# A change to a kernel

A Trainium2 kernel in raw Bass. Each change is traced through the code before it is run; then its result is given, and at the end why.

## The inputs

From the reference program:

~~~python
kernel_name = 'mk_adj_resnorm_d4_adj_r2_2b5698'
~~~

The reference program's inputs, by name, type and shape:

~~~text
x: float32 [2048, 64]
adj: float32 [2048, 2048]
L0_gnn_theta: float32 [2]
L0_gnn_W: float32 [64, 64]
L0_gnn_b: float32 [64]
L1_gnn_t: float32 [1]
L2_gnn_W: float32 [128, 64]
L2_gnn_b: float32 [64]
L3_gnn_weight: float32 [64, 64]
~~~

## The kernel

This version passes the check below. Parts that the changes do not touch are left out, as marked.

~~~python
from contextlib import ExitStack
import concourse.bass as bass
from concourse import mybir
ALU = mybir.AluOpType
ACT = mybir.ActivationFunctionType
AX = mybir.AxisListType
F32 = mybir.dt.float32
F16 = mybir.dt.float16
U32 = mybir.dt.uint32
P = 128
A_SCALE = 2.0 ** 12
R_SCALE = 2.0 ** 14
V_SCALE = 2.0 ** 10
EPS = 1e-5
HI, LO = 0, 1
def wait_apart(eng, sem, value):
    if not isinstance(value, int):
        value = eng.to_reg(value)
        eng.wait_ge(sem, 1)
    eng.wait_ge(sem, value)
class Steps:
    def __init__(self, eng, sem):
        self.eng, self.sem, self.base, self.n = eng, sem, 0, 0
    def done(self, ins):
        ins.then_inc(self.sem, 1)
# ... lines 26 to 28 left out
    def link(self, ins):
        self.done(ins)
        self.settle()
# ... lines 32 to 42 left out
def graph_layers(nc, xT, x, adj, adjT, tables, theta, w0T, b0, w2, b2, w3, xw_dram, r_dram, out):
    N, F = x.shape
    KB = N // P
    CW = 512
    CH = N // CW
    DIAG = CW // P
    TOP = 4
    UNIT = 4
    LISTED = UNIT * P
    LAG = 2
    GB = 4
    NG = KB // GB
    FAR = 4096.0
    with ExitStack() as ctx:
        def sb(name, shape, dt):
            return ctx.enter_context(nc.sbuf_tensor(name, shape, dt))
        def sem(name):
            return ctx.enter_context(nc.semaphore(name))
# ... lines 61 to 63 left out
        g_bc = sb("g_bc", [P, N], F32)
        listed_f = sb("listed_f", [P, UNIT, P], F32)
        listed = sb("listed", [P, UNIT, 2, P], F16)
        xb = sb("xb", [P, KB, F], F32)
        x1 = sb("x1", [P, KB, F], F32)
        x1_pair = sb("x1_pair", [P, KB, 2, F], F16)
        node16 = sb("node16", [P, KB], F16)
        list_r = sb("list_r", [P, KB * KB], U32)
        list_at = sb("list_at", [P, KB * KB], U32)
        pick_r = sb("pick_r", [P, UNIT], U32)
        pick_at = sb("pick_at", [P, UNIT], U32)
        more_units = sb("more_units", [P, 1], U32)
        gathered = sb("gathered", [P, TOP, F], F32)
        y0 = sb("y0", [P, F], F32)
        ident = sb("ident", [P, P], F32)
        ident16 = sb("ident16", [P, P], F16)
        ones16 = sb("ones16", [P, P], F16)
        w2_s = sb("w2_s", [P, 2, 2 * F], F32)
        w3_s = sb("w3_s", [P, 2, F], F32)
        bias2 = sb("bias2", [P, F], F32)
# ... lines 84 to 95 left out
        d2 = sb("d2", [P, KB], F32)
        dinv2 = sb("dinv2", [P, KB], F32)
# ... lines 98 to 104 left out
        best = sb("best", [P, 8], F32)
        next_best = sb("next_best", [P, 8], F32)
        next_idx = sb("next_idx", [P, 8], U32)
        gather_idx = sb("gather_idx", [P, TOP], U32)
        stats = sb("stats", [P, GB, 6], F32)
        moments = sb("moments", [P, 2, GB, 2], F32)
        sd = sb("sd", [P, 2, GB], F32)
        rs = sb("rs", [P, 2, GB], F32)
        shift = sb("shift", [P, 2, GB], F32)
        red = sb("red", [P, GB], F32)
# ... lines 115 to 120 stand in the diff
        rows = [flat(slots[:, u]).bitcast(F32) for u in range(2)]
        nat = [slots[:, 2 + u] for u in range(2)]
        r_out = [slots[:, UNIT], row[:, :].bitcast(F16).rearrange("p (u n) -> p u n", u=2)]
        xT_s = g_bc[0:F, :]
        t0_diag, own_t = listed_f[:, 2, :], listed_f[:, 3, :]
        tri, iota16 = listed[:, 0, HI, :], listed[:, 0, LO, :]
        w0_s = x1_pair[0:F, 0:2, :, :].rearrange("p a b f -> p (a b f)")[:, 0:2 * F].bitcast(F32)
# ... lines 128 to 133 stand in the diff
        tables_s = g_bc[:, 0:NT]
        tri_f, iota_f = tables_s[:, 0:P], tables_s[:, P:2 * P]
        base_f, node_f = tables_s[:, 2 * P:2 * P + KB * KB], tables_s[:, 2 * P + KB * KB:NT]
        lower_w, upper_w = 3 * HALF * P // 2, 3 * HALF * KB // 2
        lower = row[:, 0:lower_w].bitcast(F16).rearrange("p (h k c) -> p h k c", h=3, c=P)
        upper = row[:, lower_w:lower_w + upper_w].bitcast(F16).rearrange("p (h k c) -> p h k c", h=3, c=KB)
        at_tab = [NT]
        def tab(width):
            at_tab[0] += width
            return g_bc[:, at_tab[0] - width:at_tab[0]]
# ... lines 144 to 147 left out
        number_f = tab(KB * KB)
        assert at_tab[0] <= N
        place_f = listed_f[:, 0:2, :].rearrange("p b c -> p (b c)")
# ... lines 151 to 155 left out
        def carve_nodes():
            return carve(KB * F).rearrange("p (k f) -> p k f", f=F)
        x2, x3, x1_part = carve_nodes(), carve_nodes(), carve_nodes()
        u_top, u_bot, z_part = carve_nodes(), carve_nodes(), carve_nodes()
        pair2 = carve(KB * F).bitcast(F16).rearrange("p (k u f) -> p k u f", u=2, f=F)
        pair3 = carve(KB * F).bitcast(F16).rearrange("p (k u f) -> p k u f", u=2, f=F)
        ta = carve(GB * F).rearrange("p (k f) -> p k f", f=F)
        tb = carve(GB * F).rearrange("p (k f) -> p k f", f=F)
        x_t = [carve(GB * F) for _ in range(2)]
# ... lines 165 to 194 left out
        onehot_used = sem("onehot_used")
        units_ready = sem("units_ready")
        lists_ready = sem("lists_ready")
        r_loaded = [sem(f"r_loaded{b}") for b in range(UNIT)]
        listed_loaded = [sem(f"listed_loaded{b}") for b in range(UNIT)]
        listed_hi = sem("listed_hi")
        listed_ready = sem("listed_ready")
        slot_used = [sem(f"slot_used{b}") for b in range(UNIT - 1)]
# ... lines 203 to 206 left out
        row_used = sem("row_used")
        moments_ready = sem("moments_ready")
        sd_ready = sem("sd_ready")
        root_in = sem("root_in")
        root_out = sem("root_out")
        vec_ready = sem("vec_ready")
        mv_ready = sem("mv_ready")
        gdiag_ready = sem("gdiag_ready")
        gbank_ready = sem("gbank_ready")
        g_ready = sem("g_ready")
        idx_ready = sem("idx_ready")
        rows_gathered = sem("rows_gathered")
        x1_ready = sem("x1_ready")
        acc_ready = sem("acc_ready")
        x_ready = sem("x_ready")
        xt_ready = sem("xt_ready")
        xt_copied = sem("xt_copied")
        u_ready = sem("u_ready")
        u_evac = sem("u_evac")
# ... lines 226 to 230 left out
        dve_step = sem("dve_step")
        late_step = sem("late_step")
        def a_block(part, k, i):
            return at[:, part, k, bass.ts(i, P)]
# ... lines 235 to 239 left out
        def unit_count(eng):
            eng.wait_ge(units_ready, 1)
            return eng.value_load(more_units[0:1, 0:1], min_val=0, max_val=(KB - 1 + UNIT - 1) // UNIT - 1)
        block = ctx.enter_context(nc.Block())
        @block.sync
        def _(sp):
            sp.dma_start(rows[0], adj[0:P, :]).then_inc(rows_loaded[0], 16)
            sp.dma_start(th[:, :], theta.partition_broadcast(P)).then_inc(const_loaded, 16)
            sp.dma_start(rows[1], adj[P:2 * P, :]).then_inc(rows_loaded[1], 16)
# ... lines 249 to 252 left out
            def row_block(r, u, following=True):
                sp.wait_ge(r_ready, r + 1)
                if following:
                    sp.dma_start(rows[u], adj[bass.ds((r + 2) * P, P), :]).then_inc(rows_loaded[u], 16)
                sp.dma_start(r_dram[bass.ds(r * P, P), :], r_out[u].rearrange("p u n -> p (u n)")) \
# ... lines 258 to 261 left out
            sp.dma_start(xw_dram.rearrange("(k p) f -> p k f", p=P), xw_s).then_inc(xw_stored, 16)
# ... lines 263 to 265 left out
            for half in range(2):
                sp.dma_start(w2_s[half * F:half * F + F, half, :], w2).then_inc(const_loaded, 16)
                sp.dma_start(w3_s[half * F:half * F + F, half, :], w3).then_inc(const_loaded, 16)
# ... lines 269 to 275 left out
            own = slots[:, UNIT].rearrange("p u n -> p (u n)")
            sp.dma_start(own, r_dram[0:P, :]).then_inc(own_loaded, 16)
            with sp.Fori(1, KB) as i:
                sp.wait_ge(own_used, i)
                sp.dma_start(own, r_dram[bass.ds(i * P, P), :]).then_inc(own_loaded, 16)
# ... lines 281 to 287 left out
        def _(pool):
            nc.gpsimd.memset(ones16[:, :], 1.0).then_inc(pool_step, 1)
            pool.wait_ge(pool_step, 1)
            nc.gpsimd.affine_select(out=ident[:, :], in_=ones16[:, :], compare_op=ALU.is_equal, fill=0.0, base=0,
# ... lines 292 to 295 left out
            nc.gpsimd.memset(w3_s[:, :, :], 0.0).then_inc(w_zeroed, 1)
            pool.wait_ge(tables_loaded, 16)
            nc.gpsimd.tensor_copy(tri, tri_f).then_inc(tables_copied, 1)
            nc.gpsimd.tensor_copy(iota16, iota_f).then_inc(tables_copied, 1)
# ... lines 300 to 306 stand in the diff
                    if not first:
                        pool.wait_ge(listed_ready, v * UNIT + (b + 1 - UNIT))
                    nc.gpsimd.tensor_copy(pick_at[:, b:b + 1], list_at[:, bass.ds(slot0 + b, 1)]) \
                        .then_inc(pool_step, 1)
                    wait_apart(pool, pool_step, v * (2 * UNIT) + (2 * b + 3))
                    pool.indirect_dma_start(
# ... lines 313 to 318 stand in the diff
                        else:
                            pool.wait_ge(tile_ready, v * CH)
                    nc.gpsimd.tensor_copy(pick_r[:, b:b + 1], list_r[:, bass.ds(slot0 + b, 1)]) \
                        .then_inc(pool_step, 1)
                    wait_apart(pool, pool_step, v * (2 * UNIT) + (2 * b + 4))
                    pool.indirect_dma_start(
# ... lines 325 to 336 stand in the diff
            for u in range(2):
                pool.wait_ge(r_stored[u], 16 * KB // 2)
            pool.wait_ge(tp_ready[3], KB)
            gather_unit(0)
# ... lines 341 to 350 stand in the diff
            nc.scalar.activation(t01[:, :], th[:, :], ACT.Exp, scale=-1.0).then_inc(exp_done, 1)
            def row_block(r, u, turn):
                late = not (isinstance(r, int) and r < 2)
                act.wait_ge(rows_loaded[u], 16 * turn + 16)
                if late:
# ... lines 356 to 367 stand in the diff
                act.wait_ge(tp_ready[t], r + 1)
                half = t % 2 * KB // 2
                nc.scalar.copy(at[:, t // 2, half:half + KB // 2, bass.ds(r * P, P)],
                               banks[t][:, :].bitcast(F16).rearrange("p (k c) -> p k c", c=P)).then_inc(tp_evac[t], 1)
            row_block(0, 0, 0)
            row_block(1, 1, 0)
            for h in range(2):
                act.wait_ge(xw_ready, h + 1)
                nc.scalar.copy(xw_s[:, h * KB // 2:(h + 1) * KB // 2, :],
                               XW[h][:, :].rearrange("p (k f) -> p k f", f=F)).then_inc(xw_copied, 1)
# ... lines 378 to 380 left out
            act.wait_ge(root_in, 1)
            nc.scalar.activation(droot[:, :], u_s[:, :], ACT.Sqrt).then_inc(root_out, 1)
            more = unit_count(act)
            units, total = more + 1, more * KB + KB
            nc.scalar.copy(sd[:, 1, 0:1], eps_s[:, 0:1]).then_inc(tile_evac, CH)
# ... lines 386 to 391 stand in the diff
                    for k in range(HALF):
                        nc.scalar.activation(lower[:, n % 3, k, :], iota16, ACT.Square,
                                             bias=pos_f[:, n * HALF + k:n * HALF + k + 1]).then_inc(act_step, 1)
                    act_steps += HALF
# ... lines 396 to 407 stand in the diff
                        act.wait_ge(slot_used[b], v)
                    else:
                        act.wait_ge(tile_ready, v * CH)
                act.wait_ge(listed_loaded[b], v * 16 + 16)
                nc.scalar.activation(listed[:, b, HI, :], listed_f[:, b, :], ACT.Copy, scale=A_SCALE) \
                    .then_inc(listed_hi, 1)
            def evacuate_row(v):
                if not (isinstance(v, int) and v == 0):
                    act.wait_ge(row_used, v)
                for c in range(CH):
                    act.wait_ge(tile_ready, v * CH + (c + 1))
                    nc.scalar.copy(row[:, bass.ts(c, CW)], banks[c][:, :]).then_inc(tile_evac, 1)
            def unit(v, after_first=True):
                for b in range(UNIT - 1):
                    split_listed(v + 1, b)
                evacuate_row(v)
                split_listed(v + 1, UNIT - 1)
                if after_first:
                    deviation0(v - 1)
            def deviation0(v):
                act.wait_ge(moments_ready, v + 1)
                nc.scalar.activation(sd[:, 0, 0:1], moments[:, 0, 0, 1:2], ACT.Sqrt, bias=eps_s[:, 0:1]) \
# ... lines 430 to 435 stand in the diff
            deviation0(more * KB + (KB - 2))
            deviation0(more * KB + (KB - 1))
            roots = [2]
            def root(out_ap, in_ap, bias_ap=0.0):
                roots[0] += 1
                act.wait_ge(root_in, roots[0])
                nc.scalar.activation(out_ap, in_ap, ACT.Sqrt, bias=bias_ap).then_inc(root_out, 1)
            def deviation(n):
                root(sd[:, n % 2, :], moments[:, n % 2, :, 1], eps_s[:, 0:1])
            def turn_features(n):
                act.wait_ge(xt_ready, n + 1)
                nc.scalar.copy(x_t[n % 2], banks[2 * (n % 2)][:, 0:GB * F]).then_inc(xt_copied, 1)
            def evacuate_features(n, parts):
                act.wait_ge(u_ready, n + 1)
                g, width = n % NG, F * len(parts)
                u = banks[2 * (n % 2) + 1][:, 0:GB * width].rearrange("p (k f) -> p k f", f=width)
                for at_f, dst in parts:
                    nc.scalar.copy(dst[:, g * GB:g * GB + GB, :], u[:, :, at_f:at_f + F]).then_inc(u_evac, 1)
            deviation(0)
            for g in range(NG):
# ... lines 456 to 458 left out
                evacuate_features(g, [(F, u_bot), (0, u_top)])
# ... lines 460 to 466 left out
            def last_norm(g):
                act.wait_ge(shift_ready, g + 1)
                n = (2 * NG + g) % 2
                for b in range(GB // 2, GB):
                    ins = nc.scalar.activation(x4[:, g * GB + b, :], [ta, tb][n][:, b, :], ACT.Identity,
                                               bias=shift[:, n, b:b + 1], scale=rs[:, n, b:b + 1])
                ins.then_inc(out_act, 1)
# ... lines 474 to 479 left out
        def _(dve):
# ... lines 481 to 483 left out
            def row_block(r, u, turn):
# ... lines 485 to 489 left out
                nc.vector.scalar_tensor_tensor(nat[u][:, LO, :], rows[u], A_SCALE, nat[u][:, HI, :],
                                               ALU.mult, ALU.subtract).then_inc(lo_ready, 1)
# ... lines 492 to 500 left out
                nc.vector.tensor_tensor(r_out[u][:, LO, own], own_t, r_out[u][:, HI, own],
                                        ALU.subtract).then_inc(r_ready, 1)
                dve.wait_ge(r_ready, r + 1)
            def evacuate(r, t):
                dve.wait_ge(tp_ready[t], r + 1)
                nc.vector.tensor_copy(at[:, t // 2, KB // 2:KB, bass.ds(r * P, P)],
                                      banks[t][:, :].bitcast(F16).rearrange("p (k c) -> p k c", c=P)) \
                    .then_inc(tp_evac[t], 1)
# ... lines 509 to 524 left out
            def root(value):
                value.then_inc(root_in, 1)
                roots[0] += 1
            def wait_root():
                dve.wait_ge(root_out, roots[0])
            def split_vec():
                link(nc.vector.tensor_scalar(vec[:, :], vec[:, :], V_SCALE, None, ALU.mult))
                link(nc.vector.tensor_copy(vec16[:, :, HI], vec[:, :]))
                nc.vector.tensor_tensor(vec16[:, :, LO], vec[:, :], vec16[:, :, HI], ALU.subtract) \
                    .then_inc(vec_ready, 1)
            def matvec_out(n):
                dve.wait_ge(mv_ready, n + 1)
                link(nc.vector.tensor_copy(mv_s[:, :, :], VEC[:, 0:2 * KB].rearrange("p (k t) -> p k t", t=2)))
                link(nc.vector.tensor_tensor(vec[:, :], mv_s[:, :, 0], mv_s[:, :, 1], ALU.add))
                link(nc.vector.tensor_scalar(vec[:, :], vec[:, :], 1.0 / (A_SCALE * V_SCALE), None, ALU.mult))
            root(nc.vector.tensor_scalar(u_s[:, :], d_scaled[:, :], 1.0 / A_SCALE, None, ALU.mult))
            dve.wait_ge(root_in, 1)
            link(nc.vector.tensor_scalar(rdeg[:, :], u_s[:, :], 1.0, 1.0, ALU.add, ALU.max))
# ... lines 543 to 552 left out
            nc.vector.tensor_scalar(pos_f, flags16, -FAR, FAR, ALU.mult, ALU.add).then_inc(tables_ready, 1)
            dve.wait_ge(tables_ready, 1)
            dve.wait_ge(pos_ready, 1)
            link(nc.vector.tensor_tensor(pos_f, pos_f, POS[:, 0:KB * KB], ALU.add))
            link(nc.vector.tensor_reduce(u_s[:, :], COUNTS[:, 0:KB * KB].rearrange("p (r k) -> p r k", k=KB),
                                         AX.X, ALU.add))
            link(nc.vector.tensor_reduce(red[:, 0:1], u_s[:, :], AX.X, ALU.max))
            link(nc.vector.tensor_scalar(red[:, 1:2], red[:, 0:1], float(LISTED), None, ALU.is_gt))
            for n in range(2, (KB - 1 + UNIT - 1) // UNIT):
                link(nc.vector.tensor_scalar(red[:, 2:3], red[:, 0:1], float(LISTED * n), None, ALU.is_gt))
                link(nc.vector.tensor_tensor(red[:, 1:2], red[:, 1:2], red[:, 2:3], ALU.add))
            nc.vector.tensor_copy(more_units[:, :], red[:, 1:2]).then_inc(units_ready, 1)
            link(nc.vector.tensor_scalar(place_f, pos_f, 1.0 / P, -0.498, ALU.mult, ALU.add))
            link(nc.vector.tensor_scalar(place_f, place_f, 1.5 * 2.0 ** 23, None, ALU.add))
            link(nc.vector.tensor_scalar(place_f, place_f, -1.5 * 2.0 ** 23, None, ALU.add))
            link(nc.vector.scalar_tensor_tensor(lower16, place_f, -float(P), pos_f, ALU.mult, ALU.add))
            def evacuate_lists(half):
                dve.wait_ge(onehot_used, KB * (half + 1))
                cols = slice(half * KB * HALF, (half + 1) * KB * HALF)
                link(nc.vector.tensor_scalar(number_f[:, cols], LISTS[:, cols], 0.0, node_f[:, 0:1],
                                             ALU.is_equal, ALU.mult))
                link(nc.vector.tensor_tensor(number_f[:, cols], number_f[:, cols], LISTS[:, cols], ALU.add))
                link(nc.vector.tensor_scalar(list_r[:, cols], number_f[:, cols], -1.0, None, ALU.add))
                nc.vector.tensor_tensor(list_at[:, cols], LISTS[:, cols], base_f[:, cols], ALU.add) \
                    .then_inc(lists_ready, 1)
            def onehots(n):
                h, buf, cols = n % 2, n % 3, slice(n * HALF, n * HALF + HALF)
                if n >= 3:
                    dve.wait_ge(onehot_used, n - 2)
                link(nc.vector.tensor_tensor(upper[:, buf], iota16[:, 0:KB].unsqueeze(1).to_broadcast([P, HALF, KB]),
                                             upper16[:, cols].unsqueeze(2).to_broadcast([P, HALF, KB]),
                                             ALU.is_equal))
                ins = nc.vector.tensor_tensor(upper[:, buf], upper[:, buf],
                                              node16[:, h * HALF:h * HALF + HALF].unsqueeze(2)
                                              .to_broadcast([P, HALF, KB]), ALU.mult)
                if not by_act(n):
                    step.done(ins)
                    ins = nc.vector.tensor_tensor(lower[:, buf], iota16.unsqueeze(1).to_broadcast([P, HALF, P]),
                                                  lower16[:, cols].unsqueeze(2).to_broadcast([P, HALF, P]),
                                                  ALU.is_equal)
                ins.then_inc(onehot_dve, 1)
# ... lines 594 to 609 stand in the diff
            root(nc.vector.scalar_tensor_tensor(d2[:, :], vec[:, :], t01[:, 1:2], d2[:, :], ALU.mult, ALU.add))
            wait_root()
            link(nc.vector.reciprocal(dinv2[:, :], dinv2[:, :]))
            link(nc.vector.tensor_tensor(g_col[:, :], dinv[:, :], dinv2[:, :], ALU.mult))
            step.done(nc.vector.tensor_scalar(g_out[:, :], g_col[:, :], 1.0 / (A_SCALE * R_SCALE), None, ALU.mult))
            link(nc.vector.scalar_tensor_tensor(q_col[:, :], dinv2[:, :], A_SCALE * R_SCALE, droot[:, :],
                                                ALU.mult, ALU.mult))
# ... lines 617 to 622 stand in the diff
                    ins = nc.vector.tensor_tensor(g_diag[:, q, part],
# ... lines 624 to 635 stand in the diff
                step.settle_apart()
                for b in range(len(h)):
                    ins = nc.vector.bn_aggr(moments[:, n, b, :], stats[:, b, :])
                    if b < len(h) - 1:
                        step.done(ins)
# ... lines 641 to 650 stand in the diff
                link(nc.vector.tensor_tensor(row[:, :], row[:, :], g_bc[:, :], ALU.mult))
                own = bass.ds(i * P, P)
                step.done(nc.vector.scalar_tensor_tensor(row[:, own], ident[:, :], q_col[:, bass.ds(i, 1)], row[:, own],
                                                    ALU.mult, ALU.add))
            def select(v):
                step.link_apart(nc.vector.max(next_best[:, :], row[:, :]))
                nc.vector.max_index(next_idx[:, :], next_best[:, :], row[:, :]).then_inc(row_used, 1)
            def hand_over(v):
# ... lines 659 to 671 stand in the diff
                dve.wait_ge(sd_ready, v + 1)
                link(nc.vector.reciprocal(rs[:, 0, 0:1], sd[:, 0, 0:1]))
                link(nc.vector.tensor_scalar(x1[:, bass.ds(i, 1), :].squeeze(1), h0, moments[:, 0, 0, 0:1],
                                             rs[:, 0, 0:1], ALU.subtract, ALU.mult))
                link(nc.vector.tensor_scalar(x1_pair[:, bass.ds(i, 1), HI, :].squeeze(1),
                                             x1[:, bass.ds(i, 1), :].squeeze(1), V_SCALE, None, ALU.mult))
                nc.vector.scalar_tensor_tensor(x1_pair[:, bass.ds(i, 1), LO, :].squeeze(1),
                                               x1[:, bass.ds(i, 1), :].squeeze(1), V_SCALE,
                                               x1_pair[:, bass.ds(i, 1), HI, :].squeeze(1),
                                               ALU.mult, ALU.subtract).then_inc(x1_ready, 1)
            def unit(v, after_first=True):
                for b in range(UNIT - 1):
                    split_listed(v + 1, b)
                scale_row(v)
                split_listed(v + 1, UNIT - 1)
                step.settle_apart()
                select(v)
# ... lines 689 to 703 stand in the diff
                                                  ALU.mult))
            step.settle()
            own = bass.ts(KB - 1, P)
            step.done(nc.vector.scalar_tensor_tensor(row[:, own], ident[:, :], q_col[:, KB - 1:KB], row[:, own],
# ... lines 708 to 715 stand in the diff
            link(nc.vector.tensor_scalar(x1_part, x1[:, :, :], 0.9, 1.0, ALU.mult, ALU.add))
            def group(t, g):
                return t[:, g * GB:g * GB + GB, :]
            def spread(col):
                return col.unsqueeze(2).to_broadcast([P, GB, F])
# ... lines 721 to 724 left out
            def norm_group(dst, h, signal, count):
# ... lines 726 to 728 left out
                for b in range(GB):
                    ins = nc.vector.tensor_scalar(dst[:, b, :], h[:, b, :], moments[:, n, b, 0:1], rs[:, n, b:b + 1],
                                                  ALU.subtract, ALU.mult)
                    if b < GB - 1:
                        step.done(ins)
                ins.then_inc(signal, 1)
                dve.wait_ge(signal, count)
            unscale = 1.0 / (A_SCALE * V_SCALE)
            def acc(layer, g):
                dve.wait_ge(acc_ready, 2 * layer + g // (NG // 2) + 1)
                return banks[[4, 6, 4][layer] + g * GB * F // 512][:, (g * GB * F) % 512:(g * GB * F) % 512 + GB * F] \
                    .rearrange("p (k f) -> p k f", f=F)
            def feature_pair(n, pair, evacuations):
                g = n % NG
                dve.wait_ge(u_evac, evacuations)
                link(nc.vector.tensor_scalar(group(pair[:, :, HI, :], g), group(u_bot, g), V_SCALE, None, ALU.mult))
                nc.vector.scalar_tensor_tensor(group(pair[:, :, LO, :], g), group(u_bot, g), V_SCALE,
                                               group(pair[:, :, HI, :], g), ALU.mult, ALU.subtract) \
                    .then_inc(pair_ready, 1)
            for g in range(NG):
                link(nc.vector.scalar_tensor_tensor(ta, acc(0, g), unscale, group(x1, g), ALU.mult, ALU.mult))
                link(nc.vector.tensor_reduce(red[:, :], ta, AX.X, ALU.add))
                link(nc.vector.scalar_tensor_tensor(ta, spread(red[:, :]), -0.01, group(x1_part, g),
                                                    ALU.mult, ALU.add))
# ... lines 753 to 782 left out
            def last_norm(g):
                n = (2 * NG + g) % 2
                dve.wait_ge(root_out, roots[0] - (g + 1 < NG))
# ... lines 786 to 788 left out
                for b in range(GB // 2):
                    ins = nc.vector.tensor_scalar(x4[:, g * GB + b, :], [ta, tb][n][:, b, :], moments[:, n, b, 0:1],
# ... lines 791 to 793 left out
                ins.then_inc(out_dve, 1)
# ... lines 795 to 805 left out
        def _(pe):
            def features0():
                pe.wait_ge(xw_in_loaded, 32)
                for k in range(KB):
                    ins = nc.tensor.matmul(XW[k // (KB // 2)][:, bass.ts(k % (KB // 2), F)], xT_s[:, bass.ts(k, P)],
                                           w0_s, start=True, stop=True)
                    if k % (KB // 2) == KB // 2 - 1:
                        ins.then_inc(xw_ready, 1)
# ... lines 814 to 817 left out
            def row_block(r, u):
                for t in range(4):
# ... lines 820 to 824 left out
                    for k in range(KB // 2):
                        ins = nc.tensor.transpose(banks[t][:, :].bitcast(F16)[:, bass.ts(k, P)],
                                                  nat[u][:, part, bass.ts(h * KB // 2 + k, P)], ident16[:, :])
                    ins.then_inc(tp_ready[t], 1)
                    if t == 1:
                        for k in range(KB):
                            nc.tensor.matmul(FLAGS[:, bass.ds(r * KB + k, 1)], nat[u][:, HI, bass.ts(k, P)],
                                             ones16[:, 0:1], start=True, stop=True, skip_group_check=True)
# ... lines 833 to 841 left out
            def positions():
# ... lines 843 to 846 left out
                for s in range(1, KB):
                    nc.tensor.matmul(pos[:, :, s:KB], ones16[:, :], flags[:, :, 0:KB - s], start=False,
                                     stop=(s == KB - 1), skip_group_check=True)
                nc.tensor.matmul(COUNTS[:, 0:KB * KB], ones16[:, :], flags16, start=True, stop=True) \
                    .then_inc(pos_ready, 1)
            def list_step(n):
                r, h = n // 2, n % 2
                buf = n % 3
                pe.wait_ge(onehot_dve, n + 1)
                if by_act(n):
                    pe.wait_ge(onehot_act, n // 3 + 1)
                for k in range(HALF):
                    ins = nc.tensor.matmul(LISTS[:, r * KB:r * KB + KB], lower[:, buf, k, :], upper[:, buf, k, :],
                                           start=(h == 0 and k == 0), stop=(h == 1 and k == HALF - 1),
                                           skip_group_check=True)
                ins.then_inc(onehot_used, 1)
            def matvec(n):
                pe.wait_ge(vec_ready, n + 1)
                for i in range(KB):
                    for k in range(KB):
                        nc.tensor.matmul(VEC[:, 2 * i:2 * i + 2], a_block(HI, k, i), vec16[:, k, :],
# ... lines 868 to 889 stand in the diff
                              start, stop, skip=True)
            more = unit_count(pe)
            units, total = more + 1, more * KB + KB
            def row_of_products(i):
                pe.wait_ge(own_loaded, 16 * i + 16)
                for c in range(CH):
# ... lines 896 to 904 stand in the diff
                        pe.wait_ge(r_loaded[b], v * 16 + 16)
                        pe.wait_ge(listed_ready, v * UNIT + (b + 1))
                        for c in range(CH):
                            if b == 0:
                                pe.wait_ge(tile_evac, v * CH + (c + 1))
                            ins = block_products(listed[:, b, HI, :], listed[:, b, LO, :], b, c, False,
                                                 b == UNIT - 1)
                            if b == UNIT - 1:
                                ins.then_inc(tile_ready, 1)
                        if b < UNIT - 1:
                            ins.then_inc(slot_used[b], 1)
            def aggregate(first_bank, pair, ks):
                per = 512 // F
# ... lines 918 to 921 left out
                for i, k in order:
                    ins = triple(banks[first_bank + i // per][:, bass.ts(i % per, F)], a_block(HI, k, i),
                                 a_block(LO, k, i), pair[:, k, HI, :], pair[:, k, LO, :],
                                 k == 0 and i % per == 0, k == KB - 1, skip=True)
                    if k == KB - 1 and i % per == per - 1:
                        ins.then_inc(acc_ready, 1)
# ... lines 928 to 933 stand in the diff
            def project(n, w, width):
                g = n % NG
                src = [x2, x3][n // NG]
                pe.wait_ge(x_ready, n + 1)
                if n >= 2:
                    pe.wait_ge(u_evac, 2 * (n - 1) if n <= NG + 1 else NG + n - 1)
                for b in range(0, GB, 2):
                    ins = nc.tensor.transpose(banks[2 * (n % 2)][:, bass.ts(b // 2, P)],
                                              src[:, g * GB + b:g * GB + b + 2, :].rearrange("p k f -> p (k f)"),
                                              ident[:, :])
                ins.then_inc(xt_ready, 1)
                pe.wait_ge(xt_copied, n + 1)
                for b in range(GB // 2):
                    ins = nc.tensor.matmul(banks[2 * (n % 2) + 1][:, bass.ts(b, 2 * width)],
                                           x_t[n % 2][:, bass.ts(b, P)], w[:, :, :].rearrange("p b f -> p (b f)"),
                                           start=True, stop=True)
                ins.then_inc(u_ready, 1)
            pe.wait_ge(const_loaded, 96)
            for layer, (w, width, pair, first_bank) in enumerate([(w2_s, 2 * F, pair2, 6), (w3_s, F, pair3, 4)]):
# ... lines 953 to 959 left out
def kernel(x, adj, L0_gnn_theta, L0_gnn_W, L0_gnn_b, L1_gnn_t, L2_gnn_W, L2_gnn_b, L3_gnn_weight):
# ... lines 961 to 974 left out
    ], axis=1).astype(np.float32)
# ... lines 976 to 997 left out
~~~

## The check

Each version is built for the chip and then run in the instruction-level simulator with its race detector on. The run must end, and the outputs must be finite and agree with the reference within bounds. A version can fail by a data race, a semaphore race, a deadlock, NaN or inf, wrong values, a read of memory that it has not written, or a refusal by the build. The simulator fills memory that was never written with NaN and refuses most reads of bytes that still belong to an earlier tile. The race detector takes semaphore waits and drains, with what follows from them, as order. Queue order serves between TensorE's matmuls and transposes, except in the row-tile case below; on another engine it does not order a compute instruction's write after an earlier compute instruction's read, whatever the distance. It also counts as data races, when nothing orders them, two engines on one PSUM bank and 32-partition quadrant, reads included; two matmuls from different row tiles of one tiling mode into one bank and quadrant; and two Pool instructions in which different Q7 cores both read or both write the same 16 partitions, the cores being counted from each operand's start partition. A wait on an engine's compute instruction covers its earlier compute instructions. Most reads of SBUF or PSUM bytes last written under another tensor's name are refused, padding included.

## Change 1, to the kernel above

~~~diff
--- before.py
+++ after.py
@@ -115,6 +115,8 @@
         banks = [ctx.enter_context(nc.psum_tensor(f"bank{i}", [P, 512], F32)) for i in range(8)]
         FLAGS, COUNTS, VEC, POS = banks[5], banks[4], banks[6], banks[7]
         LISTS = banks[5]
+        G_BANKS = banks[4:8]
+        EARLY = 10
         XW = [banks[6], banks[7]]
         def flat(t):
             return t.rearrange("p u n -> p (u n)")
@@ -128,6 +130,7 @@
         bias0 = gathered[:, 1, :]
         h0 = gathered[:, 0, :]
         xw_s = x1[:, :, :]
+        gathered_last = g_bc[:, 0:TOP * F].rearrange("p (s f) -> p s f", f=F)
         g_diag = row[:, :].bitcast(F16).rearrange("p (q u k c) -> p q u k c", q=CH, u=2, c=P)
         HALF = KB // 2
         NT = P + P + KB * KB + KB
@@ -300,7 +303,7 @@
             nc.gpsimd.tensor_copy(node16[:, :], node_f).then_inc(tables_copied, 1)
             more = unit_count(pool)
             units, total = more + 1, more * KB + KB
-            def gather_unit(v):
+            def gather_unit(v, before_last=None):
                 first = isinstance(v, int) and v == 0
                 slot0 = row_block_of(v, units) * KB + (v % units) * UNIT
                 for b in range(UNIT):
@@ -313,6 +316,8 @@
                         out=listed_f[:, b, :], out_offset=None, in_=adjT,
                         in_offset=bass.IndirectOffsetOnAxis(ap=pick_at[:, b:b + 1], axis=0),
                     ).then_inc(listed_loaded[b], 16)
+                    if b == UNIT - 1 and before_last is not None:
+                        gather_best(before_last)
                     if not first:
                         if b < UNIT - 1:
                             pool.wait_ge(slot_used[b], v)
@@ -325,12 +330,16 @@
                         out=slots[:, b].rearrange("p u n -> p (u n)"), out_offset=None, in_=r_dram,
                         in_offset=bass.IndirectOffsetOnAxis(ap=pick_r[:, b:b + 1], axis=0),
                     ).then_inc(r_loaded[b], 16)
-            def gather_best(v):
-                wait_apart(pool, idx_ready, v + 1)
+            def gather_best(v, last=False):
+                if last:
+                    wait_apart(pool, row_used, v + 1)
+                else:
+                    wait_apart(pool, idx_ready, v + 1)
+                into, idx = (gathered_last, next_idx) if last else (gathered[:, :, :], gather_idx)
                 for s in range(TOP):
                     pool.indirect_dma_start(
-                        out=gathered[:, s, :], out_offset=None, in_=xw_dram,
-                        in_offset=bass.IndirectOffsetOnAxis(ap=gather_idx[:, s:s + 1], axis=0),
+                        out=into[:, s, :], out_offset=None, in_=xw_dram,
+                        in_offset=bass.IndirectOffsetOnAxis(ap=idx[:, s:s + 1], axis=0),
                     ).then_inc(rows_gathered, 16)
             pool.wait_ge(lists_ready, 1)
             pool.wait_ge(xw_stored, 16)
@@ -341,10 +350,9 @@
             pool.wait_ge(lists_ready, 2)
             gather_unit(1)
             with pool.Fori(2, total) as v:
-                gather_unit(v)
-                gather_best(v - 2)
+                gather_unit(v, before_last=v - 2)
             gather_best(more * KB + (KB - 2))
-            gather_best(more * KB + (KB - 1))
+            gather_best(more * KB + (KB - 1), last=True)
         @block.scalar
         def _(act):
             act.wait_ge(const_loaded, 16)
@@ -356,12 +364,12 @@
                     act.wait_ge(tp_ready[3], r - 1)
                 nc.scalar.activation(nat[u][:, HI, :], rows[u], ACT.Copy, scale=A_SCALE,
                                      accum_out=d_scaled[:, bass.ds(r, 1)]).then_inc(hi_ready, 1)
-                evacuate(r, 0)
                 act.wait_ge(c_ready, r + 1)
                 if late:
                     act.wait_ge(r_stored[u], 16 * turn)
                 nc.scalar.activation(r_out[u][:, HI, :], rows[u], ACT.Copy, scale=c_row[:, bass.ds(r, 1)]) \
                     .then_inc(rhi_ready, 1)
+                evacuate(r, 0)
                 evacuate(r, 2)
                 evacuate(r, 3)
             def evacuate(r, t):
@@ -386,6 +394,9 @@
             act.wait_ge(places_ready, 1)
             act_steps = 0
             for n in range(2 * KB):
+                if n == KB + EARLY:
+                    act.wait_ge(root_in, 2)
+                    nc.scalar.activation(dinv2[:, :], d2[:, :], ACT.Sqrt).then_inc(root_out, 1)
                 if by_act(n):
                     if n >= 3:
                         act.wait_ge(onehot_used, n - 2)
@@ -396,12 +407,6 @@
                     act.wait_ge(act_step, act_steps)
                     nc.scalar.activation(lower[:, n % 3], lower[:, n % 3], ACT.Relu, bias=one_s[:, 0:1], scale=-1.0) \
                         .then_inc(onehot_act, 1)
-            act.wait_ge(root_in, 2)
-            nc.scalar.activation(dinv2[:, :], d2[:, :], ACT.Sqrt).then_inc(root_out, 1)
-            act.wait_ge(lists_ready, 2)
-            for q in range(CH):
-                act.wait_ge(gbank_ready, q + 1)
-                nc.scalar.mul(g_bc[:, bass.ts(q, CW)], VEC[:, :], 1.0 / V_SCALE).then_inc(g_ready, 1)
             def split_listed(v, b):
                 if not (isinstance(v, int) and v == 0):
                     if b < UNIT - 1:
@@ -430,6 +435,10 @@
                     .then_inc(sd_ready, 1)
             for b in range(UNIT):
                 split_listed(0, b)
+            act.wait_ge(lists_ready, 2)
+            for q in range(CH):
+                act.wait_ge(gbank_ready, q + 1)
+                nc.scalar.mul(g_bc[:, bass.ts(q, CW)], G_BANKS[q][:, :], 1.0 / V_SCALE).then_inc(g_ready, 1)
             unit(0, after_first=False)
             with act.Fori(1, more * KB + (KB - 1)) as v:
                 unit(v)
@@ -594,16 +603,16 @@
             dve.wait_ge(r_stored[1], 16 * KB // 2)
             link(nc.vector.tensor_copy(upper16, place_f))
             nc.vector.tensor_scalar(pos_f, lower16, -1.0, None, ALU.mult).then_inc(places_ready, 1)
-            for n in range(KB):
+            for n in range(EARLY):
                 onehots(n)
-            evacuate_lists(0)
             matvec_out(0)
             link(nc.vector.tensor_tensor(u_s[:, :], vec[:, :], dinv[:, :], ALU.mult))
             link(nc.vector.tensor_tensor(vec[:, :], u_s[:, :], dinv[:, :], ALU.mult))
             split_vec()
-            for n in range(KB, 2 * KB):
+            for n in range(EARLY, KB + EARLY):
                 onehots(n)
-            evacuate_lists(1)
+                if n == KB + 2:
+                    evacuate_lists(0)
             matvec_out(1)
             link(nc.vector.tensor_tensor(vec[:, :], vec[:, :], dinv[:, :], ALU.mult))
             link(nc.vector.tensor_scalar(d2[:, :], u_s[:, :], t01[:, 0:1], 1.0, ALU.mult, ALU.add))
@@ -617,6 +626,9 @@
             link(nc.vector.tensor_scalar(vec[:, :], g_col[:, :], V_SCALE, None, ALU.mult))
             link(nc.vector.tensor_copy(g_hi[:, :], vec[:, :]))
             link(nc.vector.tensor_tensor(u_s[:, :], vec[:, :], g_hi[:, :], ALU.subtract))
+            for n in range(KB + EARLY, 2 * KB):
+                onehots(n)
+            evacuate_lists(1)
             def spread_g(q):
                 blocks = slice(q * DIAG, q * DIAG + DIAG)
                 for part, g in ((HI, vec), (LO, u_s)):
@@ -624,12 +636,17 @@
                                                   ident[:, :].unsqueeze(1).to_broadcast([P, DIAG, P]),
                                                   g[:, blocks].unsqueeze(2).to_broadcast([P, DIAG, P]), ALU.mult)
                     ins.then_inc(gdiag_ready, 1)
-            spread_g(0)
+            def split_listed(v, b):
+                dve.wait_ge(listed_hi, v * UNIT + (b + 1))
+                nc.vector.scalar_tensor_tensor(listed[:, b, LO, :], listed_f[:, b, :], A_SCALE, listed[:, b, HI, :],
+                                               ALU.mult, ALU.subtract).then_inc(listed_ready, 1)
+            for b in range(UNIT):
+                split_listed(0, b)
+            for q in range(CH):
+                spread_g(q)
             dve.wait_ge(xb_loaded, 32)
             link(nc.vector.tensor_tensor(xb[:, :, :], xb[:, :, :],
                                          bias0.unsqueeze(1).to_broadcast([P, KB, F]), ALU.add))
-            for q in range(1, CH):
-                spread_g(q)
             def measure(n, h):
                 for b in range(len(h)):
                     step.done(nc.vector.bn_stats(stats[:, b, :], h[b]))
@@ -641,10 +658,6 @@
                 return ins
             more = unit_count(dve)
             units, total = more + 1, more * KB + KB
-            def split_listed(v, b):
-                dve.wait_ge(listed_hi, v * UNIT + (b + 1))
-                nc.vector.scalar_tensor_tensor(listed[:, b, LO, :], listed_f[:, b, :], A_SCALE, listed[:, b, HI, :],
-                                               ALU.mult, ALU.subtract).then_inc(listed_ready, 1)
             def scale_row(v):
                 i = row_block_of(v, units)
                 dve.wait_ge(tile_evac, v * CH + 2 * CH)
@@ -659,13 +672,14 @@
                 dve.wait_ge(row_used, v + 1)
                 step.done(nc.vector.tensor_copy(best[:, :], next_best[:, :]))
                 nc.vector.tensor_copy(gather_idx[:, :], next_idx[:, 0:TOP]).then_inc(idx_ready, 1)
-            def finish(v):
+            def finish(v, rows=gathered[:, :, :], weights=best):
                 i = row_block_of(v, units)
+                h0 = rows[:, 0, :]
                 dve.wait_ge(rows_gathered, v * 64 + 64)
                 step.settle()
-                link(nc.vector.tensor_tensor(gathered[:, :, :], gathered[:, :, :],
-                                             best[:, 0:TOP].unsqueeze(2).to_broadcast([P, TOP, F]), ALU.mult))
-                link(nc.vector.tensor_reduce(y0[:, :], gathered[:, :, :].rearrange("p s f -> p f s"), AX.X, ALU.add))
+                link(nc.vector.tensor_tensor(rows, rows, weights[:, 0:TOP].unsqueeze(2).to_broadcast([P, TOP, F]),
+                                             ALU.mult))
+                link(nc.vector.tensor_reduce(y0[:, :], rows.rearrange("p s f -> p f s"), AX.X, ALU.add))
                 link(nc.vector.scalar_tensor_tensor(h0, y0[:, :], g_out[:, bass.ds(i, 1)],
                                                     xb[:, bass.ds(i, 1), :].squeeze(1), ALU.mult, ALU.add))
                 measure(0, [h0]).then_inc(moments_ready, 1)
@@ -689,15 +703,12 @@
                 if after_first:
                     finish(v - 1)
                 hand_over(v)
-            for b in range(UNIT):
-                split_listed(0, b)
             dve.wait_ge(g_ready, CH)
             unit(0, after_first=False)
             with dve.Fori(1, more * KB + (KB - 1)) as v:
                 step.enter(v - 1, 11)
                 unit(v)
                 step.leave(more * KB + (KB - 2))
-            finish(more * KB + (KB - 2))
             for c in range(CH):
                 dve.wait_ge(tile_ready, total * CH - (CH - 1 - c))
                 step.done(nc.vector.tensor_tensor(row[:, bass.ts(c, CW)], banks[c][:, :], g_bc[:, bass.ts(c, CW)],
@@ -708,8 +719,8 @@
                                                      ALU.mult, ALU.add))
             step.settle_apart()
             select(total - 1)
-            hand_over(total - 1)
-            finish(more * KB + (KB - 1))
+            finish(more * KB + (KB - 2))
+            finish(more * KB + (KB - 1), gathered_last, next_best)
             step = Steps(dve, late_step)
             link = step.link
             dve.wait_ge(x1_ready, total)
@@ -868,22 +879,23 @@
                                          start=(k == 0), stop=False, skip_group_check=True)
                         nc.tensor.matmul(VEC[:, 2 * i:2 * i + 1], a_block(LO, k, i), vec16[:, k, HI:HI + 1],
                                          start=False, stop=(k == KB - 1), skip_group_check=True)
-                    list_step(n * KB + i)
+                    if n == 1 or i >= KB - EARLY:
+                        list_step(n * KB + i - (KB - EARLY))
                 nc.tensor.matmul(VEC[:, 2 * KB:2 * KB + 1], ident16[:, :], ident16[:, 0:1],
                                  start=True, stop=True).then_inc(mv_ready, 1)
             def spread_g(q):
                 pe.wait_ge(gdiag_ready, 2 * q + 2)
-                if q:
-                    pe.wait_ge(g_ready, q)
-                nc.tensor.matmul(VEC[:, :], ones16[:, :], g_diag[:, q, HI].rearrange("p k c -> p (k c)"),
+                nc.tensor.matmul(G_BANKS[q][:, :], ones16[:, :], g_diag[:, q, HI].rearrange("p k c -> p (k c)"),
                                  start=True, stop=False)
-                nc.tensor.matmul(VEC[:, :], ones16[:, :], g_diag[:, q, LO].rearrange("p k c -> p (k c)"),
+                nc.tensor.matmul(G_BANKS[q][:, :], ones16[:, :], g_diag[:, q, LO].rearrange("p k c -> p (k c)"),
                                  start=False, stop=True).then_inc(gbank_ready, 1)
             for t in range(4):
                 pe.wait_ge(tp_evac[t], KB)
             positions()
             matvec(0)
             matvec(1)
+            for n in range(KB + EARLY, 2 * KB):
+                list_step(n)
             def block_products(lhs_hi, lhs_lo, slot, c, start, stop):
                 cols = bass.ts(c, CW)
                 return triple(banks[c][:, :], lhs_hi, lhs_lo, slots[:, slot, HI, cols], slots[:, slot, LO, cols],
@@ -896,9 +908,6 @@
                     pe.wait_ge(tile_evac, units * (i * CH) + (c + 1))
                     ins = block_products(a_block(HI, i, i), a_block(LO, i, i), UNIT, c, True, False)
                 ins.then_inc(own_used, 1)
-                if i == 0:
-                    for q in range(CH):
-                        spread_g(q)
                 with pe.Fori(0, units) as g:
                     v = units * i + g
                     for b in range(UNIT):
@@ -928,6 +937,9 @@
             for i in range(KB + LAG):
                 if i < KB:
                     row_of_products(i)
+                if i == 0:
+                    for q in range(CH):
+                        spread_g(q)
                 if i >= LAG:
                     pe.wait_ge(x1_ready, units * (i - LAG + 1))
                     aggregate(4, x1_pair, [i - LAG])
~~~

### Trace

1. Hunks in order.
- Names: `G_BANKS = banks[4:8]`, `EARLY = 10`; `gathered_last` is a view of g_bc.
- Pool: `gather_best(v-2)` moves inside `gather_unit(v)`, before the last unit's slot wait. The last gather waits on row_used, reads next_idx and writes gathered_last.
- ACT: `evacuate(r, 0)` moves after the r_out activation. The dinv2 root moves into the one-hot loop at n = 26. The g_bc copies move after the first split_listed and read G_BANKS.
- DVE: one-hots are split 0..9, 10..25, 26..31. `evacuate_lists(0)` moves to after onehots(18), and `evacuate_lists(1)` to after 31. split_listed(0, b) comes before spread_g, and all spreads run together. The second-last finish follows the last select; the last finish uses gathered_last and next_best.
- PE: matvec carries list steps shifted by 6. Steps 26..31 follow it. spread_g writes four banks, after row_of_products(0).

2. PE list steps. `if n == 1 or i >= KB - EARLY: list_step(n * KB + i - (KB - EARLY))`. The COUNTS shape and CH banks point to KB = 16. For n = 0, i = 6..15 gives steps 0..9. For n = 1, i = 0..15 gives 10..25. The added loop gives 26..31. Every step occurs once, in order. DVE makes 0..9 before matvec_out(0), and 10..25 after split_vec, which raises vec_ready for matvec(1). PE reaches mv_ready each time, so there is no cycle here.

3. ACT root at n = 26. It waits `root_in, 2`. DVE raises that after onehots(25) and matvec_out(1). For its by_act steps below 26, ACT waits only on onehot_used up to n-2, which PE supplies. DVE then waits for the root before building 26. ACT has no wait of its own on onehot_dve to get there. The order is acyclic.

4. evacuate_lists(0) at n = 18. Could PE be writing the LISTS bank at the time?
The DVE side is `dve.wait_ge(onehot_used, KB * (half + 1))`, that is 16, then a read of `LISTS[:, 0:128]` by the tensor_scalar, again by the add, and again for list_at. LISTS is banks[5], and all 128 partitions are read.
The PE side is list_step(16): `pe.wait_ge(onehot_dve, n + 1)` = 17, plus onehot_act where by_act holds, then matmuls into `LISTS[:, r * KB:r * KB + KB]` with r = 8, columns 128..143 of the same bank 5.
In the old code DVE evacuated after onehots(15), so onehot_dve stood at 16 and PE could not enter step 16 until DVE had passed the reads and built one-hot 16. The old placement was itself the guard.
Now onehots(16), (17) and (18) raise onehot_dve to 17, 18 and 19 before the evacuation. onehots(18) waits onehot_used >= 16, which covers steps 0..15 only, as does the wait of 16 inside evacuate_lists.

5. Does something else order steps 16..18 against the reads? Going one way, DVE would need to wait for onehot_used >= 19; its next such wait is in onehots(19), for 17, after the reads. Going the other way, PE would need a signal raised after the reads. Its waits inside matvec(1) are vec_ready (already 2), onehot_dve (already up to 19) and onehot_act. The ACT one-hots depend on onehot_used and act_step, not on lists_ready. The first signal PE can see from after the reads is onehot_dve = 20, for step 19. So the matmuls of steps 16, 17 and 18 are unordered with three DVE reads of bank 5. The columns are disjoint, but the Trainium skill's PSUM page says that two engines on one bank and quadrant collide even at disjoint columns, and that the guard must be by bank and quadrant. This is a finding. It holds whether or not by_act chooses one of the three steps.

6. evacuate_lists(1) waits 32, the total number of steps, and PE's next write to bank 5 is spread_g(1), which waits gdiag_ready 4 from later DVE work. That one is ordered.

7. G_BANKS reuse. COUNTS (bank 4), POS (7), VEC (6) and LISTS (5) are all read by DVE before its spread_g increments, and PE waits for those. aggregate(4, ...) waits x1_ready, which comes after DVE's `wait_ge(g_ready, CH)`, so the ACT reads of banks 4 and up are over.

8. g_diag overlays lower and upper in row. DVE writes it after onehot_used 32, so the PE reads are over. evacuate_row(0) follows ACT's gbank_ready 4, so PE has read g_diag. iota16 is listed[:, 0, LO]: DVE overwrites it after onehot_used 32 and after listed_hi, which follows ACT's last one-hot. tri sits in HI and positions() is long past. The definitions of lower16, upper16 and flags16 are left out, so an overlay of listed by them cannot be judged.

9. spread_g after row_of_products(0). With units = 1, v = 0 needs tile_evac <= 4, supplied by the eps_s copy. listed_ready 4 comes from the new early splits on DVE, and PE then reaches spread_g, so ACT passes gbank_ready. With units = 2, v = 1 would need tile_evac 5, which ACT supplies only after gbank_ready, which PE raises only later: a deadlock. That depends on more_units for the drawn inputs, which is not printed. The collision of step 4 happens earlier in the run, in any case.

10. Tail. gathered_last is written after row_used = total. That increment is on max_index, after DVE's multiplies by g_bc. finish(last) waits on rows_gathered and scales by next_best, which no later select changes; best stays intact for the previous row. In gather_unit(v), idx_ready v-1 comes from hand_over(v-2), which needs nothing from unit v. This part closes. The row_block reordering on ACT delays only tp_evac[0]; its partners are partly left out.

11. Weighing. The bank 5 overlap between DVE's evacuate_lists(0) and PE's list steps 16..18 lacks an ordering edge on every schedule and comes before the main loop. The deadlock is conditional on units >= 2 and comes later. The forecast is a data race in the form of a PSUM bank conflict.

Verdict before the run: it fails with a data race (chance of passing: 6 in 100).

### Result

The version failed with a data race.

~~~text
PsumBankConflict: PSUM bank conflict (core 0): DVE READ(bank5) and the earlier PE WRITE(bank5) both use PSUM bank 5, partitions 0-31, and nothing orders them: the earlier instruction is PE instruction #1675 and engine DVE is only synchronized with PE instructions through #1635.
Prior Instruction I-3424 :  PE Matmult out=[dt.float32@bank5_set+128:[[512, 128], [1, 16]]] in=[dt.float16@row_set+3312:[[4096, 128], [1, 16]], dt.float16@row_set+1920:[[4096, 128], [1, 128]]] start_tensor_calc=False stop_tensor_calc=False tile_size=(128, 128) tile_position=(0, 0)  update:S[onehot_used]++1
Current Instruction I-1243 : DVE TensorScalarPtr wait:S[onehot_used]>=16 out=[dt.float32@g_bc_set+1168:[[2048, 128], [1, 128]]] in=[dt.float32@bank5_set:[[512, 128], [1, 128]], 0, dt.float32@g_bc_set+512:[[2048, 128], [1, 1]]] op0=AluOpType.is_equal reverse0=False op1=AluOpType.mult reverse1=False apply_transpose=False is_tensor_scalar_addr=False is_scalar_tensor_tensor=False is_tensor_tensor_scan=False negate_second_output=False  update:S[dve_step]++1
~~~

## Trying a fix

Steps 4 and 5 found it: PE #1675 is list_step(16)'s last matmul (+128, r = 8); the DVE read waits only onehot_used>=16. The same slip, a lost placement guard: the last gather's rows_gathered increments can fill the wait of `finish(more * KB + (KB - 2))`.

~~~diff
--- before.py
+++ after.py
@@ -333,4 +333,5 @@
             def gather_best(v, last=False):
                 if last:
+                    pool.wait_ge(rows_gathered, v * 64)
                     wait_apart(pool, row_used, v + 1)
                 else:
@@ -612,5 +613,5 @@
             for n in range(EARLY, KB + EARLY):
                 onehots(n)
-                if n == KB + 2:
+                if n == KB - 1:
                     evacuate_lists(0)
             matvec_out(1)
~~~

After onehots(15), onehot_dve is 16, so PE cannot enter step 16 before the bank 5 reads; onehot_used reaches 16 from steps already supplied, without a cycle. The new Pool wait puts the last 64 increments after those the second-last finish counts, and nothing it needs comes later from Pool. The remaining risk is step 9's deadlock, should the drawn inputs give units above 1, or an overlay in a left-out line. Chance of passing: 80 in 100.

The patched version passed the check.

The run confirms that the two edits together pass; it tested neither alone, so the Pool wait is not proven necessary, and the patched version was not run on a chip. The patch cures the bank fault. DVE no longer builds one-hots 16 to 18 before `evacuate_lists(0)`, so PE cannot run list steps 16 to 18 during it. Steps 16 to 31 could instead write bank 4, whose COUNTS are already read, with `evacuate_lists(1)` reading there. Step 9's deadlock did not arise.

## Why change 1 failed

The deciding rule is in the message and the Trainium skill's PSUM page: two engines on one bank and quadrant collide, disjoint columns included. Before change 1, onehots(16) came after the evacuation, so `pe.wait_ge(onehot_dve, n + 1)` kept PE out of the bank until the reads were done.

The page measured TensorE writes against VectorE reads raising PSUM_COLLISION and mostly returning wrong data, so an actual overlap on a chip would raise that error and could corrupt the lists; this kernel is not run there.

The second guard follows another rule, which no run tested alone. Here, for DMA increments under a `wait_ge`, an increment that the wait does not count is safe only when ordered after the wait or after the increments counted. The last gather's had neither order: before change 1, `hand_over(total - 1)` raised idx_ready only after the second-last finish had passed its wait on rows_gathered, and that protected it.

The trace in hindsight. The forecast was right; steps 4 and 5 decided it.

Step 10 is false at "This part closes". The final gather needs only row_used = total, raised by select before `finish(more * KB + (KB - 2))`. Both gathers may then be in flight on rows_gathered, and the last one's increments can help meet the earlier wait, a semaphore race (no run shows it). In the patched version Pool first waits until the earlier gathers are complete.

Step 3's "waits only on onehot_used" is false: `act.wait_ge(act_step, act_steps)` is also there, harmlessly.

Step 9's deadlock for units = 2 also stands in the patched version, where spread_g still follows row_of_products(0); the passing run did not meet it. Step 2 inferred KB = 16, which the 2048-wide g_bc supports. Step 8 left an overlay open on left-out lines.

To carry over. When a PSUM evacuation is moved past later producer signals, recount which writes those signals release into the same bank and quadrant, whatever the columns. When a DMA is allowed to start earlier, check whether it shares a semaphore with one still in flight.
